# A change to a kernel

A Trainium2 kernel in raw Bass. Each change is traced through the code before it is run; then its result is given, and at the end why.

## The inputs

The reference program's inputs, by name, type and shape:

~~~text
x: float32 [4, 512, 512]
ctx_2048: float32 [4, 64, 512]
mask_BxS2_ik0: int32 [4, 64]
L0_xattn_Wq: float32 [512, 512]
L0_xattn_bq: float32 [512]
L0_xattn_Wk: float32 [512, 512]
L0_xattn_bk: float32 [512]
L0_xattn_Wv: float32 [512, 512]
L0_xattn_bv: float32 [512]
L0_xattn_Wo: float32 [512, 512]
L0_xattn_bo: float32 [512]
L0_xattn_ln_gamma: float32 [512]
L0_xattn_ln_beta: float32 [512]
L0_xattn_residual_scale: float32 []
L0_ffn_router_w: float32 [8, 512]
L0_ffn_down_w: float32 [8, 16, 512]
L0_ffn_up_w: float32 [8, 512, 16]
~~~

## The kernel

This version passes the check below. Parts that the changes do not touch are left out, as marked.

~~~python
from contextlib import ExitStack
import numpy as np
import concourse.bass as bass
from concourse import mybir
ALU = mybir.AluOpType
ACT = mybir.ActivationFunctionType
AX = mybir.AxisListType
F32 = mybir.dt.float32
F32R = mybir.dt.float32r
I32 = mybir.dt.int32
U8 = mybir.dt.uint8
P = 128
NH = 16
E = 8
EPS = 1e-5
RES_SCALE_MAX = 0.3
CLIP = 50.0
LIM = 10000.0
FLT_MAX = float(np.finfo(np.float32).max)
# ... lines 20 to 69 stand in the diff
    HD = H // NH
    EI = up_t.shape[0]
    EXP_I = EI // E
    KC = H // P
    NT = S // P
    NP = NH // 2
    VW = 2 * HD + 2
    FW = EI + E
    SCALE = 1.0 / float(np.sqrt(HD))
    EXP_HI = float(np.exp(np.float64(CLIP)))
# ... lines 80 to 88 stand in the diff
        def sb(name, shape, dt=F32):
            return stack.enter_context(nc.sbuf_tensor(name, shape, dt))
        def sem(name):
            return stack.enter_context(nc.semaphore(name))
        def split(name, shape):
# ... lines 94 to 105 stand in the diff
        dr_flat = dr_raw[:, :, :].rearrange("p k n -> p (k n)")
        vbd = dr_flat[:, 0:NP * VW].rearrange("p (n w) -> p n w", n=NP)
        ctx_words = KC * B * T // 4
        ctx_notnan, ctx_finite = (
            dr_flat[:, i * ctx_words:(i + 1) * ctx_words].bitcast(U8).rearrange("p (k n) -> p k n", k=KC)
            for i in range(2))
        dr_hl = sb("dr_hl", [P, KC, 2, FW], F32R)
        dr_hi, dr_lo = dr_hl[:, :, 0, :], dr_hl[:, :, 1, :]
        up_raw = sb("up_raw", [EI, H])
        up_hi, up_lo = split("up", [EI, H])
        compare = sb("compare", [P, 4, NT * E * E])
        ctx_clean = compare[:, :, :]
        k_hl = sb("k_hl", [P, 2, KC, B * T], F32R)
        kbd = sb("kbd", [P, 2 * KC, 2, 2 * T], F32R)
# ... lines 120 to 130 left out
        ctx_lim = hidden[:, 0:KC * B * T].rearrange("p (k n) -> p k n", k=KC)
        hidt_hi, hidt_lo = split("hidt", [EI, NT, P])
        ident = sb("ident", [P, P])
        least = sb("least", [P, E, E])
        ones_k = sb("ones_k", [33, P], F32R)
        ones_f = sb("ones_f", [33, P])
        bo_raw = hid_out[0:33, :]
        bo_hl = sb("bo_hl", [33, H], F32R)
        bo_hi32 = hidt_hi[0:33, :, :].rearrange("p t n -> p (t n)")
        gamma_bc = sb("gamma_bc", [P, H])
        gamma_rs = gamma_bc
        beta_bc = sb("beta_bc", [P, H])
        bv_bc = sb("bv_bc", [P, H])
        bq_sb = sb("bq_sb", [P, KC])
        bk_sb = sb("bk_sb", [P, KC])
        rs_raw = sb("rs_raw", [P, 1])
        act_first = sb("act_first", [P, 1])
        rs_sb = sb("rs_sb", [P, 1])
        rs_sq = sb("rs_sq", [P, 1])
        mask_sb = sb("mask_sb", [P, B], I32)
# ... lines 151 to 154 left out
        minus_half = sb("minus_half", [P, B * NT])
# ... lines 156 to 175 left out
        diff, beats = (compare[:, i, :].rearrange("p (t e f) -> p t e f", t=NT, e=E) for i in range(2))
        rank = sb("rank", [P, NT, E])
        kept = sb("kept", [P, NT, E])
        lsum = sb("lsum", [P, NT])
        lrec = sb("lrec", [P, NT])
        gate = sb("gate", [P, NT, E])
# ... lines 182 to 190 stand in the diff
        zeroed, ident_ok, half_ok, least_ok, ones_ok = (
            sem("zeroed"), sem("ident_ok"), sem("half_ok"), sem("least_ok"), sem("ones_ok"))
        bo_step, rs_step, mask_step, vones_ok = (
            sem("bo_step"), sem("rs_step"), sem("mask_step"), sem("vones_ok"))
        ctx_part, ctx_ok = sem("ctx_part"), sem("ctx_ok")
        wq_hi_ok, wq_lo_ok, wo_hi_ok, wo_lo_ok, ffn_hi_ok, ffn_lo_ok = [
            sem(n) for n in ("wq_hi_ok", "wq_lo_ok", "wo_hi_ok", "wo_lo_ok", "ffn_hi_ok", "ffn_lo_ok")]
        k_hi_ok, v_ok, kbd_ok, vbd_ok = sem("k_hi_ok"), sem("v_ok"), sem("kbd_ok"), sem("vbd_ok")
        ln_st_ok, ln_mv_ok, ln_ve_ok, ln_rstd_ok, hs_ok = (
            sem("ln_st_ok"), sem("ln_mv_ok"), sem("ln_ve_ok"), sem("ln_rstd_ok"), sem("hs_ok"))
        hst_hi_ok, q_hi_ok = sem("hst_hi_ok"), sem("q_hi_ok")
        exp_ok, probs_ok = sem("exp_ok"), sem("probs_ok")
        rz_ok = sem("rz_ok")
        attt_hi_ok = sem("attt_hi_ok")
        xb_ok = sem("xb_ok")
        d_st_ok, d_mv_ok, d_ve_ok, d_rstd_ok, x1_ok = (
            sem("d_st_ok"), sem("d_mv_ok"), sem("d_ve_ok"), sem("d_rstd_ok"), sem("x1_ok"))
        n_st_ok, n_mv_ok, n_ve_ok, n_rstd_ok, x1n_ok, x1t_hi_ok = (
            sem("n_st_ok"), sem("n_mv_ok"), sem("n_ve_ok"), sem("n_rstd_ok"), sem("x1n_ok"), sem("x1t_hi_ok"))
        tanh_ok, cross_ok, lmax_ok, lsub_ok, lexp_ok = (
            sem("tanh_ok"), sem("cross_ok"), sem("lmax_ok"), sem("lsub_ok"), sem("lexp_ok"))
        diff_ok, beats_ok, rank_ok, kept_ok, lsum_ok, lrec_ok, gate_ok, hid_ok, hidg_ok, hidt_hi_ok = [
            sem(n) for n in ("diff_ok", "beats_ok", "rank_ok", "kept_ok", "lsum_ok", "lrec_ok", "gate_ok",
                             "hid_ok", "hidg_ok", "hidt_hi_ok")]
        block = stack.enter_context(nc.Block())
        def wide(w):
# ... lines 217 to 251 stand in the diff
                n = len(pairs)
                for i, (w, m) in enumerate(pairs):
                    last = pe.matmul(dst, w, m, start=start and i == 0, stop=stop and i == n - 1)
                return last
            def three(hi_w, lo_w, hi_m, lo_m):
                return [(hi_w, hi_m), (hi_w, lo_m), (lo_w, hi_m)]
            def take(ring, part, use, free=mm_free):
                freed = ring.freed(part, use)
                if freed:
                    pe.wait_ge(exp_ok if freed[0] else free, freed[1])
                return ring.bank(part, use)
            def transposes(part, use, src):
                bank = ps_t[take(ring_t, part, use, t_free)]
                for c in range(len(src)):
                    mmi = pe.transpose(bank[:, c * P:(c + 1) * P], src[c], ident[:, :])
                mmi.then_inc(t_full, 1)
            def chunks(buffer, t):
                return [buffer[:, t, c * P:(c + 1) * P] for c in range(KC)]
            def hs_transpose(part, bb, t):
                pe.wait_ge(hs_ok, NT * bb + t + 1)
                transposes(part, f"h{t}", chunks(hs, t))
            def query(part, m):
                k = take(ring_r, part, CHUNK[m])
                if m == 0:
                    pe.wait_ge(t_free, ring_t.count(part, "h3"))
                pairs = []
                for c in range(KC):
# ... lines 279 to 291 stand in the diff
                c, i = p // 2, p % 2
                passes(ps_r[k][:, :],
                       three(kbd[:, c, i, :], kbd[:, KC + c, i, :], q_hi[:, c, :], q_lo[:, c, :])).then_inc(s_full, 1)
            def weigh(b, t, g):
                k = take(ring_v, b, f"v{t}{g}", v_free)
                if t == 0:
                    pe.wait_ge(probs_ok, NP * b + 4 * g + 4)
                for i in range(4):
                    p = 4 * g + i
                    mmi = pe.matmul(ps_v[k][:, i * VW:(i + 1) * VW], probs[:, p, t * P:(t + 1) * P],
                                    vbd[:, p, :], start=True, stop=True)
                mmi.then_inc(v_full, 1)
            def att_transpose(b, t):
                pe.wait_ge(v_free, ring_v.count(b, f"v{t}1"))
                transposes(b, f"c{t}", chunks(att, t))
            def project(b, t):
                pe.wait_ge(t_free, ring_t.count(b, f"c{t}"))
# ... lines 309 to 312 left out
                passes(ps_r[k][:, :], pairs).then_inc(mm_full, 1)
# ... lines 314 to 316 left out
            def down(part, j):
                for t in (2 * j, 2 * j + 1):
                    k = take(ring_v, part, f"f{t}", v_free)
                    pe.wait_ge(t_free, ring_t.count(part, f"n{t}"))
                    both, cross = ps_v[k][:, 0:2 * FW], ps_v[k][:, FW:2 * FW]
                    for c in range(KC):
                        last = c == KC - 1
                        if last:
                            pe.matmul(cross, x1t_lo[:, t, c, :], dr_hi[:, c, :], start=False, stop=False)
                        mmi = pe.matmul(both, x1t_hi[:, t, c, :], dr_hl[:, c, :, :].rearrange("p a n -> p (a n)"),
# ... lines 327 to 329 left out
                    mmi.then_inc(v_full, 1)
# ... lines 331 to 333 left out
            def up(part, t):
                if t % 2 == 0:
                    pe.wait_ge(t_free, ring_t.count(part, f"a{t // 2}"))
                k = take(ring_r, part, f"U{t}")
                passes(ps_r[k][:, :], three(hidt_hi[:, t, :], hidt_lo[:, t, :], up_hi[:, :], up_lo[:, :])
# ... lines 339 to 346 stand in the diff
                scores(b, 2)
# ... lines 348 to 353 stand in the diff
                if experts:
                    down(b, 0)
                pe.wait_ge(mm_free, ring_r.count(b, "q3"))
# ... lines 357 to 364 left out
                if ahead:
                    hs_transpose(b, b + 1, 2)
                    hs_transpose(b, b + 1, 3)
                weigh(b, 1, 0)
                weigh(b, 1, 1)
                if experts:
                    x1n_transpose(b, b - 1, 2)
# ... lines 372 to 381 stand in the diff
                    hid_transpose(b, b - 1, 0)
                weigh(b, 3, 0)
# ... lines 384 to 393 left out
                elif experts:
# ... lines 395 to 397 left out
                project(b, 2)
                project(b, 3)
# ... lines 400 to 427 stand in the diff
            x1n_transpose(AFTER, B - 1, 1)
            down(AFTER, 0)
# ... lines 430 to 439 left out
        def _(act):
            def hi(part, use, dst, done):
                act.wait_ge(t_full, ring_t.count(part, use))
                c = dst.shape[1]
# ... lines 444 to 454 stand in the diff
                               bias=ln_bias[:, bass.ds(tile, 1)], scale=ln_rstd[:, bass.ds(tile, 1)]
                               ).then_inc(hs_ok, 1)
            def x1_norm(bb, t):
                act.wait_ge(n_rstd_ok, 2 * (NT * bb + t + 1))
                act.activation(x1n[:, t, :], xs[:, NT * bb + t, :], ACT.Identity, bias=n_bias[:, t:t + 1],
                               scale=n_rstd[:, t:t + 1]).then_inc(x1n_ok, 1)
            def query_hi(part, m):
                act.wait_ge(mm_full, ring_r.count(part, CHUNK[m]))
                act.activation(q_hi[:, m, :], ps_r[ring_r.bank(part, CHUNK[m])][:, :], ACT.Identity,
                               bias=bq_sb[:, m:m + 1]).then_inc(q_hi_ok, 1)
            def key_hi(m):
                act.wait_ge(mm_full, ring_r.count(BEFORE, f"K{m}"))
                act.activation(k_hl[:, 0, m, :], ps_r[ring_r.bank(BEFORE, f"K{m}")][:, 0:B * T], ACT.Identity,
                               bias=bk_sb[:, m:m + 1]).then_inc(k_hi_ok, 1)
# ... lines 469 to 472 left out
            def hs_hi(part, t):
                hi(part, f"h{t}", hst_hi[:, t, :, :], hst_hi_ok)
# ... lines 475 to 480 left out
            def hidden_tanh(part, j):
                act.wait_ge(v_free, ring_v.count(part, f"f{2 * j + 1}"))
# ... lines 483 to 496 left out
            def step(b, experts=True, ahead=True):
                exp_scores(b, 0)
                exp_scores(b, 1)
                if experts:
                    x1_hi(b, 0)
# ... lines 502 to 509 stand in the diff
                exp_scores(b, 4)
                exp_scores(b, 5)
                exp_scores(b, 6)
                exp_scores(b, 7)
                if ahead:
# ... lines 515 to 521 stand in the diff
                    hs_norm(b + 1, 2)
                    hs_norm(b + 1, 3)
                    hs_hi(b, 2)
                    hs_hi(b, 3)
                if experts:
# ... lines 527 to 539 left out
                if experts:
# ... lines 541 to 543 left out
                att_hi(b, 2)
# ... lines 545 to 593 stand in the diff
            x1_hi(AFTER, 1)
# ... lines 595 to 605 left out
        def _(dve):
# ... lines 607 to 609 left out
            def ln_stats(tiles):
                for t in tiles:
                    dve.bn_stats(ln_st[:, t, :], xs[:, t, :]).then_inc(ln_st_ok, 1)
                for t in tiles:
                    dve.wait_ge(ln_st_ok, t + 1)
                    dve.bn_aggr(ln_mv[:, t, :], ln_st[:, t, :]).then_inc(ln_mv_ok, 1)
                some = slice(tiles[0], tiles[-1] + 1)
                dve.wait_ge(ln_mv_ok, tiles[-1] + 1)
                dve.tensor_scalar(ln_ve[:, some], ln_mv[:, some, 1], EPS, None, ALU.add).then_inc(ln_ve_ok, 1)
                dve.tensor_scalar(ln_nm[:, some], ln_mv[:, some, 0], -1.0, None, ALU.mult).then_inc(ln_ve_ok, 1)
            def lo(part, use, dst, hi_part, hi_ok, n):
# ... lines 621 to 623 left out
                dve.tensor_tensor(dst, src, hi_part.bitcast(F32), ALU.subtract).then_inc(t_free, 1)
            def hs_lo(part, bb, t):
                lo(part, f"h{t}", hst_lo[:, t, :, :], hst_hi[:, t, :, :], hst_hi_ok, NT * bb + t + 1)
# ... lines 627 to 633 left out
            def query_lo(part, bb, m):
                dve.wait_ge(q_hi_ok, KC * bb + m + 1)
                dve.scalar_tensor_tensor(q_lo[:, m, :], ps_r[ring_r.bank(part, CHUNK[m])][:, :], bq_sb[:, m:m + 1],
                                         q_hi[:, m, :].bitcast(F32), ALU.add, ALU.subtract).then_inc(mm_free, 1)
            def key_lo(m):
                dve.wait_ge(k_hi_ok, m + 1)
                dve.scalar_tensor_tensor(k_hl[:, 1, m, :], ps_r[ring_r.bank(BEFORE, f"K{m}")][:, 0:B * T],
# ... lines 641 to 648 stand in the diff
                        src = bank[rows_in, :].rearrange("p (n s d) -> p n s d", s=2, d=HD)[:, :, s, :]
                        bias = bv_bc[rows_in, :].rearrange("p (n s d) -> p n s d", s=2, d=HD)[:, :, s, :]
                        final = (i, s) == (1, 1)
                        if final:
                            dve.wait_ge(v_ok, 3 * (j + 1))
                        dve.tensor_tensor(vbd_all[rows_out, 2 * j + i, :, s * HD:(s + 1) * HD], src, bias, ALU.add
                                          ).then_inc(mm_free if final else v_ok, 1)
# ... lines 656 to 659 left out
            def normalise(b, halves):
                def values_of(half):
                    return ps_v[ring_v.bank(b, f"v{half}")][:, 0:4 * VW].rearrange("p (n w) -> p n w", n=4)
                def reciprocals(half):
                    t, g = int(half[0]), int(half[1])
                    dve.wait_ge(v_full, ring_v.count(b, f"v{half}"))
                    dve.reciprocal(rz[:, t, g, :, :], values_of(half)[:, :, 2 * HD:VW]).then_inc(rz_ok, 1)
                def product(half):
                    t, g = int(half[0]), int(half[1])
                    order = [u[1:] for u in V_STEP if u[0] == "v"]
# ... lines 670 to 680 left out
            def centre(b, tiles):
                bank = {t: ps_r[ring_r.bank(b, f"W{t}")] for t in tiles}
# ... lines 683 to 696 left out
            def residual(bb, tiles, centred):
                n = {t: NT * bb + t + 1 for t in tiles}
                x_tile = {t: xs[:, NT * bb + t, :] for t in tiles}
                dve.wait_ge(xb_ok, NT * bb + NT)
                for t in tiles:
                    dve.wait_ge(mm_free, centred[t])
                    dve.wait_ge(d_rstd_ok, n[t])
                    dve.scalar_tensor_tensor(x_tile[t], cen[:, t, :], d_rstd[:, t:t + 1], x_tile[t], ALU.mult, ALU.add
                                             ).then_inc(x1_ok, 1)
                for t in tiles:
                    hold(x1_ok, n[t])
                    dve.bn_stats(n_st[:, t, :], x_tile[t]).then_inc(n_st_ok, 1)
                for t in tiles:
                    hold(n_st_ok, n[t])
                    dve.bn_aggr(n_mv[:, t, :], n_st[:, t, :]).then_inc(n_mv_ok, 1)
                for t in tiles:
                    dve.wait_ge(n_mv_ok, n[t])
                    dve.tensor_scalar(n_nm[:, t:t + 1], n_mv[:, t, 0:1], -1.0, None, ALU.mult).then_inc(n_ve_ok, 1)
                    dve.tensor_scalar(n_ve[:, t:t + 1], n_mv[:, t, 1:2], EPS, None, ALU.add).then_inc(n_ve_ok, 1)
            def router(part, bb, j):
                n, ts = 2 * bb + j + 1, slice(2 * j, 2 * j + 2)
                for t in (2 * j, 2 * j + 1):
                    bank = ps_v[ring_v.bank(part, f"f{t}")]
# ... lines 720 to 728 left out
            def gating(part, bb, j):
# ... lines 730 to 753 left out
                dve.tensor_tensor(hidg[:, ts, :].rearrange("p t (e i) -> p t e i", e=E),
                                  hid[:, ts, :].rearrange("p t (e i) -> p t e i", e=E),
                                  gate[:, ts, :].unsqueeze(3).broadcast_to([P, 2, E, EXP_I]), ALU.mult
                                  ).then_inc(hidg_ok, 1)
            def finish(part, bb, t):
                dve.wait_ge(mm_full, ring_r.count(part, f"U{t}"))
# ... lines 760 to 766 stand in the diff
                if experts:
                    last_residual(b)
                query_lo(b, b, 2)
                if experts:
# ... lines 771 to 782 stand in the diff
                normalise(b, ["00", "01"])
                if ahead:
                    hs_lo(b, b + 1, 2)
                    hs_lo(b, b + 1, 3)
                normalise(b, ["10", "11"])
                if experts:
                    x1_lo(b, b - 1, 2)
                    x1_lo(b, b - 1, 3)
                if experts:
# ... lines 792 to 808 stand in the diff
                    gating(b, b - 1, 1)
# ... lines 810 to 822 left out
                else:
# ... lines 824 to 827 left out
                    residual(b, (0, 1), {t: ring_r.count(b, f"W{t}") for t in (0, 1)})
                    centre(b, (2,))
# ... lines 830 to 877 stand in the diff
            dve.tensor_copy(ones_k[:, :], ones_f[:, :]).then_inc(ones_ok, 1)
# ... lines 879 to 898 stand in the diff
            x1_lo(AFTER, B - 1, 1)
# ... lines 900 to 915 left out
        def _(pool):
# ... lines 917 to 923 left out
            def add_beta(bb):
                for t in range(NT):
                    xt = xs[:, NT * bb + t, :]
                    pool.tensor_tensor(xt, xt, beta_bc[:, :], ALU.add).then_inc(xb_ok, 1)
# ... lines 928 to 941 left out
            def rivals(part, bb, j):
# ... lines 943 to 945 left out
                pool.wait_ge(v_free, ring_v.count(part, f"f{2 * j + 1}"))
                pool.tensor_tensor(diff[:, ts, :, :], other, mine, ALU.subtract).then_inc(diff_ok, 1)
            def step(b, experts=True, ahead=True):
# ... lines 949 to 951 left out
                if ahead:
                    pool.wait_ge(hs_ok, NT * (b + 2))
                    add_beta(b + 1)
                if experts:
                    rivals(b, b - 1, 1)
                if not experts:
                    ln_power(3, slice(2 * NT, 3 * NT))
                    ln_power(4, slice(3 * NT, B * NT))
# ... lines 960 to 989 stand in the diff
                               ).then_inc(ffn_lo_ok, 1)
# ... lines 991 to 999 stand in the diff
            rivals(AFTER, B - 1, 0)
# ... lines 1001 to 1003 left out
def kernel(x, ctx_2048, mask_BxS2_ik0, L0_xattn_Wq, L0_xattn_bq, L0_xattn_Wk, L0_xattn_bk, L0_xattn_Wv, L0_xattn_bv,
# ... lines 1005 to 1009 left out
    H = x.shape[-1]
# ... lines 1011 to 1035 left out
~~~

## The check

Each version is built for the chip and then run in the instruction-level simulator with its race detector on. The run must end, and the outputs must be finite and agree with the reference within bounds. A version can fail by a data race, a semaphore race, a deadlock, NaN or inf, wrong values, a read of memory that it has not written, or a refusal by the build. The simulator fills memory that was never written with NaN and refuses most reads of bytes that still belong to an earlier tile.

## Change 1, to the kernel above

~~~diff
--- before.py
+++ after.py
@@ -20,50 +20,31 @@
 FLT_MIN = float(np.finfo(np.float32).tiny)
 R_STEP = ["S0", "S1", "S2", "S3", "q2", "q3", "S4", "S5", "S6", "S7", "Q0", "W0", "W1", "Q1", "U0", "U1", "U2", "U3",
           "W2", "W3"]
+R_FIRST = ["S0", "S1", "S2", "S3", "q2", "q3", "V0", "S4", "S5", "S6", "S7", "Q0", "V1", "W0", "W1", "Q1", "W2", "W3"]
+R_LAST = ["S0", "S1", "S2", "S3", "q2", "q3", "S4", "S5", "S6", "S7", "W0", "W1", "U0", "U1", "W2", "W3", "U2", "U3"]
+R_BEFORE = ["K0", "K1", "K2", "K3", "Q0", "Q1"]
 T_STEP = ["n0", "n1", "h0", "h1", "h2", "h3", "n2", "n3", "c0", "c1", "a0", "c2", "c3", "a1"]
 V_STEP = ["f0", "f1", "v00", "v01", "v10", "v11", "v20", "v21", "f2", "f3", "v30", "v31"]
-R_LAST = ["S0", "S1", "S2", "S3", "q2", "q3", "S4", "S5", "S6", "S7", "W0", "W1", "U0", "U1", "W2", "W3", "U2", "U3"]
-R_BEFORE = ["Q0", "Q1", "K0", "K1", "K2", "K3", "V0", "V1"]
-T_BEFORE = ["h0", "h1", "h2", "h3"]
-NEXT, PREVIOUS = "Qh", "nfaU"
 CHUNK = ["Q0", "Q1", "q2", "q3"]
 BEFORE, AFTER = -1, 4
+def steps_of(order, first="", last=""):
+    parts = {b: list(order) for b in range(AFTER)}
+    parts[0] = [u for u in order if u[0] not in first]
+    parts[AFTER - 1] = [u for u in order if u[0] not in last]
+    return parts
 class Ring:
-    def __init__(self, banks, order, before=(), apart="", last=()):
+    def __init__(self, banks, parts, apart=""):
         self.banks = banks
         self.apart = apart
-        steps = range(AFTER)
-        self.parts = {BEFORE: list(before)}
-        for b in steps:
-            self.parts[b] = [u for u in order if not (b == steps[0] and u[0] in PREVIOUS)
-                             and not (b == steps[-1] and u[0] in NEXT)]
-        self.parts[steps[-1]] = list(last) or self.parts[steps[-1]]
-        self.parts[AFTER] = [u for u in order if u[0] in PREVIOUS]
-        self.all = [(part, u) for part, uses in self.parts.items() for u in uses]
+        self.all = [(part, u) for part in sorted(parts) for u in parts[part]]
     def bank(self, part, use):
-        if isinstance(part, int):
-            return self.all.index((part, use)) % self.banks
-        first, second = self.bank(1, use), self.bank(2, use)
-        assert first == second
-        return first
+        return self.all.index((part, use)) % self.banks
     def count(self, part, use):
-        if isinstance(part, int):
-            apart = use[0] == self.apart
-            return sum((u[0] == self.apart) == apart for _, u in self.all[:self.all.index((part, use)) + 1])
-        first, second = self.count(1, use), self.count(2, use)
-        return (part - 1) * (second - first) + first
-    def count_before(self, part, use):
-        if isinstance(part, int):
-            return self.count(part - 1, use)
-        first, second = self.count(0, use), self.count(1, use)
-        return (part - 1) * (second - first) + first
+        apart = use[0] == self.apart
+        return sum((u[0] == self.apart) == apart for _, u in self.all[:self.all.index((part, use)) + 1])
     def freed(self, part, use):
-        if isinstance(part, int):
-            at = self.all.index((part, use)) - self.banks
-            return None if at < 0 else (self.all[at][1][0] == self.apart, self.count(*self.all[at]))
-        (kind, first), (same_kind, second) = self.freed(1, use), self.freed(2, use)
-        assert kind == same_kind
-        return kind, (part - 1) * (second - first) + first
+        at = self.all.index((part, use)) - self.banks
+        return None if at < 0 else (self.all[at][1][0] == self.apart, self.count(*self.all[at]))
 def build(nc, x, ctx_t, mask_t, wq_t, bq, wk_t, bk, wv_t, bv, wo_t, bo, gamma, beta, rs, router_t, down_t, up_t, out):
     B, S, H = x.shape
     T = ctx_t.shape[1] // B
@@ -80,9 +61,11 @@
     EXP_LO = float(np.exp(np.float64(-CLIP)))
     ONE = 1.0 + 1e-8
     assert T * 2 == P and H % P == 0 and S == NT * P and HD == 32 and NT == 4 and EI == P
-    ring_r = Ring(4, R_STEP, R_BEFORE, apart="S", last=R_LAST)
-    ring_t = Ring(2, T_STEP, T_BEFORE)
-    ring_v = Ring(2, V_STEP)
+    ring_r = Ring(4, {BEFORE: R_BEFORE, 0: R_FIRST, 1: R_STEP, 2: R_STEP, 3: R_LAST,
+                      AFTER: [f"U{t}" for t in range(NT)]}, apart="S")
+    ring_t = Ring(2, {BEFORE: ["h0", "h1", "h2", "h3"], **steps_of(T_STEP, "na", "h"),
+                      AFTER: ["n0", "n1", "n2", "n3", "a0", "a1"]})
+    ring_v = Ring(2, {**steps_of(V_STEP, "f"), AFTER: ["f0", "f1", "f2", "f3"]})
     assert B == AFTER
     stack = ExitStack()
     with stack:
@@ -94,12 +77,13 @@
             return sb(name + "_hi", shape, F32R), sb(name + "_lo", shape, F32R)
         xs = sb("xs", [P, B * NT, H])
         stage = sb("stage", [P, 2 * KC, H])
-        wq_raw, wo_raw, probs = stage[:, 0:KC, :], stage[:, KC:, :], stage[:, :, :]
+        wq_raw, probs = stage[:, 0:KC, :], stage[:, :, :]
+        wv_raw, wo_raw = xs[:, 2 * NT:2 * NT + KC, :], xs[:, 3 * NT:3 * NT + KC, :]
         wk = sb("wk", [P, KC, H])
         att, x1n = wk, wk
-        wv = sb("wv", [P, KC, H])
-        hs, cen = wv, wv
-        ctx_sb = wo_raw[:, 0:2, :].rearrange("p a n -> p (a n)").rearrange("p (k n) -> p k n", k=KC)
+        hs = sb("hs", [P, KC, H])
+        cen = hs
+        ctx_sb = stage[:, KC:KC + 2, :].rearrange("p a n -> p (a n)").rearrange("p (k n) -> p k n", k=KC)
         wq_hi, wq_lo = split("wq", [P, KC, H])
         wo_hi, wo_lo = split("wo", [P, KC, H])
         dr_raw = sb("dr_raw", [P, KC, FW])
@@ -182,9 +166,11 @@
         def banks(name, n):
             return [stack.enter_context(nc.psum_tensor(f"{name}{i}", [P, 512], F32)) for i in range(n)]
         ps_r, ps_t, ps_v = banks("ps_r", 4), banks("ps_t", 2), banks("ps_v", 2)
-        x0_in, x0b_in, x1_in, xr_in, ctx_in, wq_in, wk_in, wv_in, wo_in, ffn_in, small_in, mask_in = [
-            sem(n) for n in ("x0_in", "x0b_in", "x1_in", "xr_in", "ctx_in", "wq_in", "wk_in", "wv_in", "wo_in",
-                             "ffn_in", "small_in", "mask_in")]
+        x0_in, x0b_in, x1_in, x2_in, x3_in, ctx_in, wq_in, wk_in, wv_in, wo_in, ffn_in = [
+            sem(n) for n in ("x0_in", "x0b_in", "x1_in", "x2_in", "x3_in", "ctx_in", "wq_in", "wk_in", "wv_in", "wo_in",
+                             "ffn_in")]
+        bqk_in, mask_in, rs_bo_in, bv_in, gamma_in, beta_in = [
+            sem(n) for n in ("bqk_in", "mask_in", "rs_bo_in", "bv_in", "gamma_in", "beta_in")]
         stored = sem("stored")
         mm_full, mm_free, t_full, t_free = sem("mm_full"), sem("mm_free"), sem("t_full"), sem("t_free")
         s_full, v_full, v_free = sem("s_full"), sem("v_full"), sem("v_free")
@@ -217,35 +203,39 @@
             return w.rearrange("(k p) n -> p k n", p=P)
         x_tiles = x.rearrange("b (t p) h -> p (b t) h", p=P)
         out_tiles = out.rearrange("b (t p) h -> p (b t) h", p=P)
-        SMALL = 16 * 8
+        def rows(v, n):
+            return v.rearrange("(a h) -> a h", a=1).broadcast_to([n, H])
         @block.sync
         def _(sp):
+            sp.dma_start(ctx_sb[:, :, :], wide(ctx_t)).then_inc(ctx_in, 16)
             sp.dma_start(xs[:, 0:2, :], x_tiles[:, 0:2, :]).then_inc(x0_in, 16)
+            sp.dma_start(wk[:, :, :], wide(wk_t)).then_inc(wk_in, 16)
             sp.dma_start(xs[:, 2:NT, :], x_tiles[:, 2:NT, :]).then_inc(x0b_in, 16)
             sp.dma_start(wq_raw[:, :, :], wide(wq_t)).then_inc(wq_in, 16)
-            sp.dma_start(ctx_sb[:, :, :], wide(ctx_t)).then_inc(ctx_in, 16)
-            sp.dma_start(wk[:, :, :], wide(wk_t)).then_inc(wk_in, 16)
-            sp.dma_start(xs[:, NT:2 * NT, :], x_tiles[:, NT:2 * NT, :]).then_inc(x1_in, 16)
-            sp.wait_ge(t_full, NT)
-            sp.dma_start(wv[:, :, :], wide(wv_t)).then_inc(wv_in, 16)
-            sp.wait_ge(ctx_ok, 1)
+            sp.dma_start(wv_raw[:, :, :], wide(wv_t)).then_inc(wv_in, 16)
             sp.dma_start(wo_raw[:, :, :], wide(wo_t)).then_inc(wo_in, 16)
+            sp.dma_start(bv_bc[:, :], rows(bv, P)).then_inc(bv_in, 16)
+            sp.wait_ge(ctx_ok, 2)
             sp.dma_start(dr_raw[:, :, 0:EI], wide(down_t)).then_inc(ffn_in, 16)
             sp.dma_start(dr_raw[:, :, EI:FW], wide(router_t)).then_inc(ffn_in, 16)
             sp.dma_start(up_raw[:, :], up_t).then_inc(ffn_in, 16)
-            sp.dma_start(xs[:, 2 * NT:, :], x_tiles[:, 2 * NT:, :]).then_inc(xr_in, 16)
+            sp.dma_start(xs[:, NT:2 * NT, :], x_tiles[:, NT:2 * NT, :]).then_inc(x1_in, 16)
+            sp.dma_start(gamma_bc[:, :], rows(gamma, P)).then_inc(gamma_in, 16)
+            sp.dma_start(beta_bc[:, :], rows(beta, P)).then_inc(beta_in, 16)
+            sp.wait_ge(wo_lo_ok, KC)
+            sp.dma_start(xs[:, 3 * NT:, :], x_tiles[:, 3 * NT:, :]).then_inc(x3_in, 16)
+            sp.wait_ge(mm_full, ring_r.count(0, "V1"))
+            sp.dma_start(xs[:, 2 * NT:3 * NT, :], x_tiles[:, 2 * NT:3 * NT, :]).then_inc(x2_in, 16)
             def store(part, bb):
                 for t in range(NT):
                     sp.wait_ge(mm_free, ring_r.count(part, f"U{t}"))
                     sp.dma_start(out_tiles[:, bass.ds(NT * bb + t, 1), :],
                                  xs[:, bass.ds(NT * bb + t, 1), :]).then_inc(stored, 16)
-            with sp.Fori(1, B - 1, 1) as b:
+            for b in range(1, B - 1):
                 store(b, b - 1)
             store(B - 1, B - 2)
             store(AFTER, B - 1)
             sp.wait_ge(stored, 16 * B * NT)
-        def rows(v, n):
-            return v.rearrange("(a h) -> a h", a=1).broadcast_to([n, H])
         @block.tensor
         def _(pe):
             def passes(dst, pairs, start=True, stop=True):
@@ -279,13 +269,18 @@
                     cols = slice(m * P, (m + 1) * P)
                     pairs += three(wq_hi[:, c, cols], wq_lo[:, c, cols], hst_hi[:, :, c, :], hst_lo[:, :, c, :])
                 passes(ps_r[k][:, :], pairs).then_inc(mm_full, 1)
-            def keys(m):
-                k = take(ring_r, BEFORE, f"K{m}")
-                passes(ps_r[k][:, 0:B * T], [(wk[:, c, m * P:(m + 1) * P], ctx_clean[:, c, :]) for c in range(KC)]
-                       ).then_inc(mm_full, 1)
+            def keys(half):
+                for m in range(KC):
+                    bank = ps_r[ring_r.bank(BEFORE, f"K{m}")]
+                    chunks_in = (2 * half, 2 * half + 1)
+                    mmi = passes(bank[:, 0:B * T],
+                                 [(wk[:, c, m * P:(m + 1) * P], ctx_clean[:, c, :]) for c in chunks_in],
+                                 start=half == 0, stop=half == 1)
+                    if half == 1:
+                        mmi.then_inc(mm_full, 1)
             def values(j):
-                k = take(ring_r, BEFORE, f"V{j}")
-                passes(ps_r[k][:, :], [(ctx_clean[:, c, j * P:(j + 1) * P], wv[:, c, :]) for c in range(KC)]
+                k = take(ring_r, 0, f"V{j}")
+                passes(ps_r[k][:, :], [(ctx_clean[:, c, j * P:(j + 1) * P], wv_raw[:, c, :]) for c in range(KC)]
                        ).then_inc(mm_full, 1)
             def scores(b, p):
                 k = take(ring_r, b, f"S{p}")
@@ -339,8 +334,10 @@
                        ).then_inc(mm_full, 1)
             def step(b, experts=True, ahead=True):
                 pe.wait_ge(kbd_ok, 4 * (b + 1))
+                pe.wait_ge(mm_free, ring_r.count(b - 1, "Q0"))
                 scores(b, 0)
                 scores(b, 1)
+                pe.wait_ge(mm_free, ring_r.count(b - 1, "Q1"))
                 if experts:
                     x1n_transpose(b, b - 1, 0)
                     x1n_transpose(b, b - 1, 1)
@@ -348,6 +345,9 @@
                 scores(b, 3)
                 query(b, 2)
                 query(b, 3)
+                if not experts:
+                    pe.wait_ge(wv_in, 16)
+                    values(0)
                 pe.wait_ge(mm_free, ring_r.count(b, "q2"))
                 scores(b, 4)
                 scores(b, 5)
@@ -372,10 +372,17 @@
                     x1n_transpose(b, b - 1, 3)
                 if ahead:
                     query(b, 0)
+                if not experts:
+                    values(1)
                 att_transpose(b, 0)
                 att_transpose(b, 1)
                 weigh(b, 2, 0)
                 weigh(b, 2, 1)
+                if not experts:
+                    pe.wait_ge(wo_hi_ok, KC)
+                    pe.wait_ge(wo_lo_ok, KC)
+                    pe.wait_ge(bo_step, 3)
+                    pe.wait_ge(ones_ok, 1)
                 project(b, 0)
                 if experts:
                     down(b, 1)
@@ -400,28 +407,24 @@
                 if not ahead:
                     up(b, 2)
                     up(b, 3)
+            pe.wait_ge(wk_in, 16)
+            pe.wait_ge(ctx_ok, 1)
+            keys(0)
             pe.wait_ge(ident_ok, 1)
-            for t in range(NT):
-                hs_transpose(BEFORE, 0, t)
+            hs_transpose(BEFORE, 0, 0)
+            hs_transpose(BEFORE, 0, 1)
+            pe.wait_ge(ctx_ok, 2)
+            keys(1)
+            hs_transpose(BEFORE, 0, 2)
+            hs_transpose(BEFORE, 0, 3)
             pe.wait_ge(wq_hi_ok, KC)
             pe.wait_ge(wq_lo_ok, KC)
             for m in range(2):
                 query(BEFORE, m)
-            pe.wait_ge(ctx_ok, 1)
-            pe.wait_ge(wk_in, 16)
-            for m in range(KC):
-                keys(m)
-            pe.wait_ge(wv_in, 16)
-            for j in range(2):
-                values(j)
-            pe.wait_ge(wo_hi_ok, KC)
-            pe.wait_ge(wo_lo_ok, KC)
-            pe.wait_ge(bo_step, 3)
-            pe.wait_ge(ones_ok, 1)
             step(0, experts=False)
             pe.wait_ge(ffn_hi_ok, 2)
             pe.wait_ge(ffn_lo_ok, 2)
-            with pe.Fori(1, B - 1, 1) as b:
+            for b in range(1, B - 1):
                 step(b)
             step(B - 1, ahead=False)
             x1n_transpose(AFTER, B - 1, 0)
@@ -444,11 +447,11 @@
                 act.copy(dst, ps_t[ring_t.bank(part, use)][:, 0:c * P].rearrange("p (c n) -> p c n", c=c)
                          ).then_inc(done, 1)
             def hs_norm(bb, t):
-                if isinstance(bb, int) and bb == 0:
+                if bb == 0:
                     act.wait_ge(ln_rstd_ok, 2 * (t // 2) + 2)
                 else:
-                    act.wait_ge(ln_rstd_ok, 6 if isinstance(bb, int) and bb == 1 else 10)
-                if not (isinstance(bb, int) and bb < 2):
+                    act.wait_ge(ln_rstd_ok, 4 + 2 * bb)
+                if bb >= 2:
                     act.wait_ge(x1_ok, NT * (bb - 2) + t + 1)
                 tile = NT * bb + t
                 act.activation(hs[:, t, :], xs[:, bass.ds(tile, 1), :], ACT.Identity,
@@ -502,8 +505,19 @@
                     x1_hi(b, 1)
                 exp_scores(b, 2)
                 exp_scores(b, 3)
+                if not experts:
+                    act.wait_ge(wo_in, 16)
+                    wo_high(0)
+                    wo_high(1)
                 query_hi(b, 2)
+                if not experts:
+                    wo_high(2)
+                    wo_high(3)
                 query_hi(b, 3)
+                if not experts:
+                    act.wait_ge(ffn_in, 48)
+                    act.copy(dr_hi[:, :, :], dr_raw[:, :, :]).then_inc(ffn_hi_ok, 1)
+                    act.copy(up_hi[:, :], up_raw[:, :]).then_inc(ffn_hi_ok, 1)
                 if ahead:
                     hs_norm(b + 1, 0)
                     hs_norm(b + 1, 1)
@@ -515,7 +529,7 @@
                     hs_hi(b, 0)
                     hs_hi(b, 1)
                 if not experts:
-                    act.wait_ge(mm_free, ring_r.count(BEFORE, "V1"))
+                    act.wait_ge(mm_free, ring_r.count(0, "V0"))
                     act.wait_ge(ffn_lo_ok, 1)
                     value_copy(0)
                 if ahead:
@@ -545,49 +559,48 @@
                 att_hi(b, 3)
                 if ahead:
                     act.wait_ge(v_full, ring_v.count(b, "v31"))
+                    if not experts:
+                        act.wait_ge(mm_free, ring_r.count(0, "V1"))
                     value_copy(b + 1)
                     query_hi(b, 1)
                 if experts:
                     hid_hi(b, 1)
                 x1_norm(b, 0)
                 x1_norm(b, 1)
+            def wo_high(c):
+                act.copy(wo_hi[:, c, :], wo_raw[:, c, :]).then_inc(wo_hi_ok, 1)
             act.wait_ge(rs_step, 1)
             act.activation(act_first[:, :], exp_min[:, :], ACT.Exp)
+            act.dma_start(bk_sb[:, :], bk).then_inc(bqk_in, 16)
+            act.dma_start(bq_sb[:, :], bq).then_inc(bqk_in, 16)
+            for half in range(2):
+                act.dma_start(mask_sb[half * T:(half + 1) * T, :], mask_t).then_inc(mask_in, 16)
+            act.dma_start(rs_raw[:, :], rs.broadcast_to([P, 1])).then_inc(rs_bo_in, 16)
+            act.dma_start(bo_raw[0:1, :], rows(bo, 1)).then_inc(rs_bo_in, 16)
+            act.dma_start(bo_raw[32:33, :], rows(bo, 1)).then_inc(rs_bo_in, 16)
             hs_norm(0, 0)
             hs_norm(0, 1)
             hs_hi(BEFORE, 0)
+            hs_hi(BEFORE, 1)
             hs_norm(0, 2)
-            hs_hi(BEFORE, 1)
             hs_norm(0, 3)
+            act.wait_ge(wq_in, 16)
+            for c in range(KC):
+                act.copy(wq_hi[:, c, :], wq_raw[:, c, :]).then_inc(wq_hi_ok, 1)
             hs_hi(BEFORE, 2)
             hs_hi(BEFORE, 3)
-            act.dma_start(bq_sb[:, :], bq).then_inc(small_in, 16)
-            act.dma_start(bk_sb[:, :], bk).then_inc(small_in, 16)
-            act.dma_start(rs_raw[:, :], rs.broadcast_to([P, 1])).then_inc(small_in, 16)
-            act.dma_start(bo_raw[0:1, :], rows(bo, 1)).then_inc(small_in, 16)
-            act.dma_start(bo_raw[32:33, :], rows(bo, 1)).then_inc(small_in, 16)
-            for half in range(2):
-                act.dma_start(mask_sb[half * T:(half + 1) * T, :], mask_t).then_inc(mask_in, 16)
-            act.dma_start(gamma_bc[:, :], rows(gamma, P)).then_inc(small_in, 16)
-            act.dma_start(beta_bc[:, :], rows(beta, P)).then_inc(small_in, 16)
-            act.dma_start(bv_bc[:, :], rows(bv, P)).then_inc(small_in, 16)
-            act.wait_ge(small_in, SMALL)
-            for m in range(2):
-                query_hi(BEFORE, m)
-            act.wait_ge(wo_in, 16)
-            for c in range(KC):
-                act.copy(wo_hi[:, c, :], wo_raw[:, c, :]).then_inc(wo_hi_ok, 1)
-                key_hi(c)
-            act.wait_ge(ffn_in, 48)
-            act.copy(dr_hi[:, :, :], dr_raw[:, :, :]).then_inc(ffn_hi_ok, 1)
+            act.wait_ge(bqk_in, 32)
+            for m in range(KC):
+                key_hi(m)
+            query_hi(BEFORE, 0)
             act.wait_ge(zeroed, 7)
             act.wait_ge(mm_free, ring_r.count(BEFORE, "K3"))
             key_blocks(0)
-            act.copy(up_hi[:, :], up_raw[:, :]).then_inc(ffn_hi_ok, 1)
+            query_hi(BEFORE, 1)
             act.wait_ge(wq_lo_ok, KC)
-            act.wait_ge(wo_lo_ok, KC)
+            act.wait_ge(ctx_ok, 2)
             step(0, experts=False)
-            with act.Fori(1, B - 1, 1) as b:
+            for b in range(1, B - 1):
                 step(b)
             step(B - 1, ahead=False)
             x1_hi(AFTER, 0)
@@ -641,8 +654,8 @@
                                          bk_sb[:, m:m + 1], k_hl[:, 0, m, :].bitcast(F32), ALU.add, ALU.subtract
                                          ).then_inc(mm_free, 1)
             def value_blocks(j):
-                bank = ps_r[ring_r.bank(BEFORE, f"V{j}")]
-                dve.wait_ge(mm_full, ring_r.count(BEFORE, f"V{j}"))
+                bank = ps_r[ring_r.bank(0, f"V{j}")]
+                dve.wait_ge(mm_full, ring_r.count(0, f"V{j}"))
                 for i in range(2):
                     for s in range(2):
                         rows_in, rows_out = slice(i * T, (i + 1) * T), slice(s * T, (s + 1) * T)
@@ -760,7 +773,7 @@
                 xt = xs[:, NT * bb + t, :]
                 dve.tensor_tensor(xt, ps_r[ring_r.bank(part, f"U{t}")][:, :], xt, ALU.add).then_inc(mm_free, 1)
             def last_residual(part):
-                residual(part - 1, (2, 3), {t: ring_r.count_before(part, f"W{t}") for t in (2, 3)})
+                residual(part - 1, (2, 3), {t: ring_r.count(part - 1, f"W{t}") for t in (2, 3)})
             def step(b, experts=True, ahead=True):
                 for p in range(4):
                     clip(b, p)
@@ -771,12 +784,19 @@
                     x1_lo(b, b - 1, 0)
                     x1_lo(b, b - 1, 1)
                 query_lo(b, b, 3)
+                if not experts:
+                    dve.wait_ge(bv_in, 16)
+                    dve.wait_ge(vones_ok, 2)
+                    value_blocks(0)
                 clip(b, 4)
                 clip(b, 5)
                 if experts:
                     router(b, b - 1, 0)
                 clip(b, 6)
                 clip(b, 7)
+                if not experts:
+                    dve.wait_ge(gamma_in, 16)
+                    dve.tensor_scalar(gamma_rs[:, :], gamma_bc[:, :], rs_sb[:, :], None, ALU.mult).then_inc(rs_step, 1)
                 if ahead:
                     hs_lo(b, b + 1, 0)
                     hs_lo(b, b + 1, 1)
@@ -792,17 +812,21 @@
                     gating(b, b - 1, 0)
                 if ahead:
                     query_lo(b, b + 1, 0)
+                if not experts:
+                    value_blocks(1)
                 att_lo(b, 0)
                 att_lo(b, 1)
                 if not experts:
-                    dve.wait_ge(xr_in, 16)
+                    dve.wait_ge(x2_in, 16)
                     ln_stats(range(2 * NT, 3 * NT))
                 normalise(b, ["20", "21"])
                 if experts:
                     router(b, b - 1, 1)
                     hid_lo(b, b - 1, 0)
                 else:
+                    dve.wait_ge(x3_in, 16)
                     ln_stats(range(3 * NT, B * NT))
+                    dve.wait_ge(rs_step, 5)
                 centre(b, (0,))
                 normalise(b, ["30", "31"])
                 if experts:
@@ -830,48 +854,50 @@
                     centre(b, (3,))
             dve.memset(exp_min[:, :], EXP_LO).then_inc(rs_step, 1)
             dve.memset(eps_sb[:, :], EPS).then_inc(rs_step, 1)
-            dve.wait_ge(x0_in, 16)
-            ln_stats(range(2))
-            dve.wait_ge(x0b_in, 16)
-            ln_stats(range(2, NT))
             def wq_low(c):
                 dve.wait_ge(wq_hi_ok, c + 1)
                 dve.tensor_tensor(wq_lo[:, c, :], wq_raw[:, c, :], wq_hi[:, c, :].bitcast(F32), ALU.subtract
                                   ).then_inc(wq_lo_ok, 1)
-            dve.wait_ge(wq_in, 16)
+            def clean(half):
+                cs, n = slice(2 * half, 2 * half + 2), 4 * half
+                dve.tensor_scalar(ctx_finite[:, cs, :], ctx_sb[:, cs, :], 0.0, 0.0, ALU.mult, ALU.is_equal
+                                  ).then_inc(ctx_part, 1)
+                dve.tensor_scalar(ctx_lim[:, cs, :], ctx_sb[:, cs, :], -LIM, LIM, ALU.max, ALU.min
+                                  ).then_inc(ctx_part, 1)
+                dve.tensor_tensor(ctx_notnan[:, cs, :], ctx_sb[:, cs, :], ctx_sb[:, cs, :], ALU.is_equal
+                                  ).then_inc(ctx_part, 1)
+                dve.wait_ge(ctx_part, n + 3)
+                dve.copy_predicated(ctx_clean[:, cs, :], ctx_notnan[:, cs, :], ctx_lim[:, cs, :]).then_inc(ctx_part, 1)
+                dve.wait_ge(ctx_part, n + 4)
+                dve.copy_predicated(ctx_clean[:, cs, :], ctx_finite[:, cs, :], ctx_sb[:, cs, :]).then_inc(ctx_ok, 1)
+            dve.wait_ge(ctx_in, 16)
+            dve.wait_ge(zeroed, 1)
+            clean(0)
+            dve.wait_ge(x0_in, 16)
+            ln_stats(range(2))
+            clean(1)
+            dve.wait_ge(x0b_in, 16)
+            ln_stats(range(2, NT))
+            hs_lo(BEFORE, 0, 0)
+            hs_lo(BEFORE, 0, 1)
             for c in range(KC):
-                dve.tensor_copy(wq_hi[:, c, :], wq_raw[:, c, :]).then_inc(wq_hi_ok, 1)
-            wq_low(0)
-            wq_low(1)
-            hs_lo(BEFORE, 0, 0)
-            wq_low(2)
-            hs_lo(BEFORE, 0, 1)
-            wq_low(3)
+                wq_low(c)
             hs_lo(BEFORE, 0, 2)
             hs_lo(BEFORE, 0, 3)
-            dve.wait_ge(ctx_in, 16)
-            dve.tensor_scalar(ctx_lim[:, :, :], ctx_sb[:, :, :], -LIM, LIM, ALU.max, ALU.min).then_inc(ctx_part, 1)
-            dve.tensor_tensor(ctx_notnan[:, :, :], ctx_sb[:, :, :], ctx_sb[:, :, :], ALU.is_equal
-                              ).then_inc(ctx_part, 1)
-            dve.tensor_scalar(ctx_finite[:, :, :], ctx_sb[:, :, :], 0.0, 0.0, ALU.mult, ALU.is_equal
-                              ).then_inc(ctx_part, 1)
-            dve.wait_ge(zeroed, 3)
-            dve.wait_ge(ctx_part, 3)
-            dve.copy_predicated(ctx_clean[:, :, :], ctx_notnan[:, :, :], ctx_lim[:, :, :]).then_inc(ctx_part, 1)
-            dve.wait_ge(ctx_part, 4)
-            dve.copy_predicated(ctx_clean[:, :, :], ctx_finite[:, :, :], ctx_sb[:, :, :]).then_inc(ctx_ok, 1)
-            dve.wait_ge(small_in, SMALL)
+            dve.wait_ge(bqk_in, 32)
+            for m in range(KC):
+                key_lo(m)
             query_lo(BEFORE, 0, 0)
-            dve.tensor_scalar(rs_sb[:, :], rs_raw[:, :], 0.0, RES_SCALE_MAX, ALU.max, ALU.min).then_inc(rs_step, 1)
-            dve.wait_ge(rs_step, 3)
-            dve.tensor_scalar(rs_sq[:, :], rs_sb[:, :], rs_sb[:, :], None, ALU.mult).then_inc(rs_step, 1)
-            dve.tensor_scalar(gamma_rs[:, :], gamma_bc[:, :], rs_sb[:, :], None, ALU.mult).then_inc(rs_step, 1)
-            query_lo(BEFORE, 0, 1)
             dve.wait_ge(mask_in, 32)
             dve.tensor_scalar(attend[:, :], mask_sb[:, :], 0.5, None, ALU.is_gt).then_inc(mask_step, 1)
             dve.wait_ge(mask_step, 1)
             dve.tensor_scalar(exp_max[:, :], attend[:, :], EXP_HI - EXP_LO, EXP_LO, ALU.mult, ALU.add
                               ).then_inc(mask_step, 1)
+            query_lo(BEFORE, 0, 1)
+            dve.wait_ge(rs_bo_in, 48)
+            dve.tensor_scalar(rs_sb[:, :], rs_raw[:, :], 0.0, RES_SCALE_MAX, ALU.max, ALU.min).then_inc(rs_step, 1)
+            dve.wait_ge(rs_step, 3)
+            dve.tensor_scalar(rs_sq[:, :], rs_sb[:, :], rs_sb[:, :], None, ALU.mult).then_inc(rs_step, 1)
             dve.wait_ge(zeroed, 5)
             dve.tensor_copy(bo_hl[0:1, :], bo_raw[0:1, :]).then_inc(bo_step, 1)
             dve.tensor_copy(bo_hi32[32:33, :], bo_raw[32:33, :]).then_inc(bo_step, 1)
@@ -879,20 +905,11 @@
             dve.wait_ge(bo_step, 2)
             dve.tensor_tensor(bo_hl[32:33, :], bo_raw[32:33, :], bo_hi32[32:33, :].bitcast(F32), ALU.subtract
                               ).then_inc(bo_step, 1)
-            for c in range(KC):
-                dve.wait_ge(wo_hi_ok, c + 1)
-                dve.tensor_tensor(wo_lo[:, c, :], wo_raw[:, c, :], wo_hi[:, c, :].bitcast(F32), ALU.subtract
-                                  ).then_inc(wo_lo_ok, 1)
-                key_lo(c)
             dve.wait_ge(x1_in, 16)
             ln_stats(range(NT, 2 * NT))
-            dve.wait_ge(vones_ok, 2)
-            for j in range(2):
-                value_blocks(j)
             dve.wait_ge(mask_step, 2)
-            dve.wait_ge(rs_step, 5)
             step(0, experts=False)
-            with dve.Fori(1, B - 1, 1) as b:
+            for b in range(1, B - 1):
                 step(b)
             step(B - 1, ahead=False)
             x1_lo(AFTER, B - 1, 0)
@@ -960,30 +977,30 @@
                 residual_powers(b, (0, 1))
                 x1_powers(b, (0, 1))
                 residual_powers(b, (2, 3))
-            pool.memset(minus_half[:, :], -0.5).then_inc(half_ok, 1)
+            pool.memset(ctx_clean[:, :, :], 0.0).then_inc(zeroed, 1)
             pool.memset(ident[:, :], 0.0).then_inc(zeroed, 1)
             pool.memset(least[:, :, :], -FLT_MIN).then_inc(zeroed, 1)
-            pool.memset(ctx_clean[:, :, :], 0.0).then_inc(zeroed, 1)
             pool.wait_ge(zeroed, 3)
             pool.affine_select(out=ident[:, :], in_=ident[:, :], compare_op=ALU.not_equal, fill=1.0, base=0,
                                pattern=[[-1, P]], channel_multiplier=1).then_inc(ident_ok, 1)
+            pool.affine_select(out=least[:, :, :], in_=least[:, :, :], compare_op=ALU.is_gt, fill=0.0, base=0,
+                               pattern=[[1, E], [-1, E]], channel_multiplier=0).then_inc(least_ok, 1)
+            pool.memset(minus_half[:, :], -0.5).then_inc(half_ok, 1)
+            pool.memset(ones_f[:, :], 1.0).then_inc(zeroed, 1)
+            pool.memset(bo_hl[:, :].bitcast(F32), 0.0).then_inc(zeroed, 1)
+            pool.memset(kbd[:, :, :, :].bitcast(F32), 0.0).then_inc(zeroed, 1)
             pool.wait_ge(half_ok, 1)
             ln_power(0, slice(0, 2))
             ln_power(1, slice(2, NT))
-            pool.affine_select(out=least[:, :, :], in_=least[:, :, :], compare_op=ALU.is_gt, fill=0.0, base=0,
-                               pattern=[[1, E], [-1, E]], channel_multiplier=0).then_inc(least_ok, 1)
-            pool.memset(ones_f[:, :], 1.0).then_inc(zeroed, 1)
-            pool.memset(bo_hl[:, :].bitcast(F32), 0.0).then_inc(zeroed, 1)
-            pool.memset(kbd[:, :, :, :].bitcast(F32), 0.0).then_inc(zeroed, 1)
             pool.memset(vbd_all[:, :, :, :], 0.0).then_inc(zeroed, 1)
             pool.wait_ge(zeroed, 7)
             for s in range(2):
                 pool.memset(vbd_all[s * T:(s + 1) * T, :, :, 2 * HD + s], ONE).then_inc(vones_ok, 1)
-            pool.wait_ge(vones_ok, 2)
-            pool.wait_ge(small_in, SMALL)
-            pool.wait_ge(hs_ok, NT)
-            add_beta(0)
             ln_power(2, slice(NT, 2 * NT))
+            for c in range(KC):
+                pool.wait_ge(wo_hi_ok, c + 1)
+                pool.tensor_tensor(wo_lo[:, c, :], wo_raw[:, c, :], wo_hi[:, c, :].bitcast(F32), ALU.subtract
+                                   ).then_inc(wo_lo_ok, 1)
             pool.wait_ge(ffn_in, 48)
             pool.wait_ge(ffn_hi_ok, 1)
             pool.tensor_tensor(dr_lo[:, :, :], dr_raw[:, :, :], dr_hi[:, :, :].bitcast(F32), ALU.subtract
@@ -991,9 +1008,12 @@
             pool.wait_ge(ffn_hi_ok, 2)
             pool.tensor_tensor(up_lo[:, :], up_raw[:, :], up_hi[:, :].bitcast(F32), ALU.subtract
                                ).then_inc(ffn_lo_ok, 1)
+            pool.wait_ge(beta_in, 16)
+            pool.wait_ge(hs_ok, NT)
+            add_beta(0)
             pool.wait_ge(least_ok, 1)
             step(0, experts=False)
-            with pool.Fori(1, B - 1, 1) as b:
+            for b in range(1, B - 1):
                 step(b)
             step(B - 1, ahead=False)
             x1_powers(B - 1, (2, 3))
~~~

### Trace

1. The diff, hunk by hunk.
- Rings: `R_FIRST` puts V0 and V1 into step 0; `R_BEFORE` becomes K0..K3, Q0, Q1; `Ring` takes explicit parts.
- Buffers: `wv_raw` and `wo_raw` alias `xs` tiles 8..11 and 12..15; `hs` takes the place of `wv`, so space is unchanged; `ctx_sb` stays in `stage[:, 4:6]`.
- Semaphores: `small_in` splits into `bqk_in`, `rs_bo_in`, `bv_in`, `gamma_in`, `beta_in`; `xr_in` into `x2_in`, `x3_in`.
- SP: loads reordered, with new waits on `ctx_ok`, `wo_lo_ok`, `mm_full`.
- PE: `keys` runs in two halves; `values` moves into step 0; waits added on Q0 and Q1.
- ACT: `wq_hi` copies arrive, the `wo_hi` and ffn copies move into step 0, small DMAs move first.
- DVE: `clean` in halves; `value_blocks` and `gamma_rs` move into step 0.
- Pool: memsets reordered, `wo_lo` arrives, `add_beta(0)` moves later.
- `Fori` loops become Python loops.

2. Ring r by hand. Banks: K0..K3 0..3, Q0 0, Q1 1, S0..S3 2,3,0,1, q2 2, q3 3, V0 0, S4..S7 1,2,3,0, Q0 1, V1 2, W0 3, W1 0, Q1 1, W2 2, W3 3. Non-S counts: K 1..4, Q0 5, Q1 6, q2 7, q3 8, V0 9, Q0 10, V1 11, W0 12, W1 13, Q1 14, W2 15, W3 16.
PE issue order of `mm_full` increments matches up to W0. DVE frees in the order key_lo x4, query_lo 0..3, value_blocks(0), query_lo(1,0), value_blocks(1), centre 0; this matches as well. S7 waits on V0 (9) and W2 on V1 (11), both produced earlier in DVE's stream. The printed order of ring t stays h0..h3, and the AFTER lists equal the old filter.

3. `keys` halves. Four groups stay open in banks 0..3; the transposes between the halves go to `ps_t`. The Trainium skill, page "PSUM — Partial Sum Buffer", states that a first matmul clears bits only in its own bank, so the partial sums survive. `keys(0)` reads chunks 0,1 after `ctx_ok` 1, and `keys(1)` follows `ctx_ok` 2. `key_hi` waits on `mm_full` m+1, which only half 1 raises.

4. `clean`. Counts: half 0 raises `ctx_part` to 3, then 4; half 1 to 7, then 8, equal to `n + 3` and `n + 4` with n = 4. `zeroed` 1 is now the `ctx_clean` memset, first on Pool. The ffn DMAs overwrite `dr_raw`, which holds the masks, only after `sp.wait_ge(ctx_ok, 2)`. `probs` overwrites `stage` after ACT's `wq_lo_ok` KC and `ctx_ok` 2.

5. The `xs` aliases. Readers of `wo_raw`: `wo_high` on ACT and the Pool subtract, which waits `wo_hi_ok` c+1; the x3 load waits `wo_lo_ok` 4 and so follows both. `wv_raw` is read by `values(0)` and `values(1)`; the x2 load waits `mm_full` 11, the V1 count. `ln_stats` on tiles 8..11 and 12..15 wait `x2_in` and `x3_in`. No cycle arises: `values(1)` precedes `att_transpose`, and DVE needs x2 only after `att_lo`.

6. Deadlock in the prologue? DVE waits `x1_in` before step 0; SP issues that load after `ctx_ok` 2 only. Pool: `ln_power(2)`, then `wo_hi_ok`, which ACT raises after `exp_scores(0, 0..3)`; these need `kbd_ok` and PE, not Pool. `hs_norm(1, 0)` waits `ln_rstd_ok` 6, produced by `ln_power(2)` ahead of the `wo` loop. For bb = 2 the wait falls from 10 to 8; `ln_power(3)` covers tiles 8..11 and gives 8, and bb = 3 waits 10. ACT's `ffn_lo_ok` 1 needs the Pool `wo_lo` loop and `ffn_hi_ok` 1, both fed earlier in ACT's stream. `wq_low` waits `wq_hi_ok`, which ACT raises after `hs_norm(0, 3)`, fed by the earlier `ln_stats(range(2, NT))`. The wait graph closes.

7. `rs_step`. Increments: two memsets (2), `rs_sb` (3), `rs_sq` (4), `gamma_rs` (5), all on DVE. The read of `rs_sb` for `gamma_rs` follows `wait_ge(rs_step, 3)`, and `centre` follows `wait_ge(rs_step, 5)`. `zeroed` 5 is still `bo_hl` and 7 still `vbd_all`.

8. Does `dr_raw` get overwritten too early as `vbd`? ACT's `value_copy(0)` follows `ffn_lo_ok` 1, the Pool read of `dr_raw`, which itself waits for the ACT read through `ffn_hi_ok` 1. `value_copy(0)` waits V0, which fills `vbd_all` batches 0,1; `value_copy(1)` additionally waits V1. `value_blocks(0)` waits `bv_in` and `vones_ok` 2.

9. The moved small DMAs. `bo_raw = hid_out[0:33, :]` and `ctx_lim = hidden[:, 0:KC * B * T]`. The definitions of `hid_out` and `hidden` are left out, so whether they share bytes is not shown. In the old code the `bo_raw` DMAs and the `ctx_lim` accesses also had no printed order between them, which speaks against an overlap. The `vbd_all` definition is left out too; its memset on Pool carries no wait on `ctx_ok`.

10. `add_beta(0)` against `hs_norm`. It waits `hs_ok` 4, so ACT's reads of tiles 0..3 are complete. Now ACT's `hs_norm(1, ·)` can raise `hs_ok` further, all from one engine, which is harmless. `residual(0)` waits `xb_ok` 4. `add_beta(1)` waits `hs_ok` 8.

11. `hs_norm(1, 0)` overwrites `hs[:, 0]`, read by the h0 transpose; ACT's `hs_hi(BEFORE, ·)` waited `t_full` earlier. `att` aliases `wk`: `normalise` follows clips of scores that follow the keys. `q_hi[:, 2]` is written after `mm_full` 7.

12. Scores against `q_lo`. `scores(0, 0)` and `scores(0, 1)` read chunk 0, after the new wait on Q0 (5); `scores(0, 2)` reads chunk 1 after Q1 (6). `kbd_ok` 4 follows `key_blocks(0)`, which waits K3 (4) and `zeroed` 7.

13. `query(BEFORE, 0)` takes bank 0 after K0's `mm_free` 1, from `key_lo(0)`. DVE reaches it after `hs_lo(BEFORE, 0, 3)`, needing `hs_hi` 3 and PE's h3, issued before. `key_lo` waits `k_hi_ok`, so ACT and DVE never share a bank at once.

14. `mask_sb`, `exp_max`, `exp_min`: `mask_in` 32 and `mask_step` 2 precede step 0. `bqk_in` 32 and `rs_bo_in` 48 are full counts. `ffn_in` 48 counts three DMAs. The Trainium skill, page "DMA: Bandwidth & Descriptors", warns against partial counts on a shared semaphore, and none is used.

15. `values(j)` reads `ctx_clean`, which aliases `compare` with `diff` and `beats`. Pool's first `rivals` comes in step 1 behind `v_free` for f1, whose matmuls PE issues after `values(1)`; matmuls complete in order. `ctx_lim` in `hidden` is reused only from step 1. `hs_norm(2, t)` in step 1 overwrites `hs`/`cen` behind `x1_ok` t+1.

16. Weighing. Every printed wait finds its increment, and each new alias has an ordering line. The riskiest new access is the x2 load over `wv_raw`, closed by `sp.wait_ge(mm_full, ring_r.count(0, "V1"))`. Remaining risk lies in the left-out buffer definitions and in the many moved waits; if it fails, a data race is likeliest. The forecast is a pass.

Verdict before the run: it passes the check (chance of passing: 62 in 100).

### Result

The version failed with a data race.

~~~text
RaceCondition: Serialization hazard (Pool instruction with Q7 core 0 writing SBUF partitions 64-79 then Pool instruction with Q7 core 4 writing SBUF partitions 64-79): the earlier instruction is Pool instruction #21 and engine Pool is only synchronized with Pool instructions through #19 when the current instruction issues; two Q7 cores both reading, or both writing, the same 16 SBUF partitions at the same time can corrupt data and hang the Pool engine (seen on trn2 hardware). Make the Pool engine wait for the earlier instruction's completion before it issues the current one.
Earlier instruction:
I-2958 :  PL Memset out=[dt.float32@vbd_all_set+135233:[[2112, 64], [66, 32]]] mode=Const constant=1065353216  update:S[vones_ok]++1
Current instruction:
I-2960 :  PL TensorTensor wait:S[ln_ve_ok]>=6 out=[dt.float32@ln_rstd_set+4:[[16, 128], [1, 4]]] in=[dt.float32@ln_ve_set+4:[[16, 128], [1, 4]], dt.float32@minus_half_set+4:[[16, 128], [1, 4]]] op=AluOpType.pow  update:S[ln_rstd_ok]++1
~~~

## Trying a fix

The earlier instruction is the second `ONE` memset. Its offset 135233 is 64 * 2112 + 65, so s = 1, partitions 64-127. Q7 cores count from the start partition of the operand, so core 0 writes 64-79. The current instruction is `ln_power(2, slice(NT, 2 * NT))`: it starts at partition 0, so core 4 writes 64-79. Its wait `ln_ve_ok` 6 concerns DVE. Pool is synchronized through #19, consistent with `pool.wait_ge(zeroed, 7)`, which precedes both `ONE` memsets; nothing covers #21. The change deleted `pool.wait_ge(vones_ok, 2)` together with the old place of `add_beta(0)`. A repair must supply the completion of both memsets before Pool's next full-height instruction. That point is before `ln_power(2, ...)`; a wait at the moved `add_beta(0)` would be too late. No other printed Pool instruction starts above partition 0.

~~~diff
--- before.py
+++ after.py
@@ -997,4 +997,5 @@
             for s in range(2):
                 pool.memset(vbd_all[s * T:(s + 1) * T, :, :, 2 * HD + s], ONE).then_inc(vones_ok, 1)
+            pool.wait_ge(vones_ok, 2)
             ln_power(2, slice(NT, 2 * NT))
             for c in range(KC):
~~~

The wait counts exactly the two memset increments, both issued earlier on Pool, so it cannot deadlock, and it orders every later Pool instruction after the shifted one. The s = 0 memset starts at partition 0, and both memsets give partitions 64-79 to no second core. DVE's own wait on `vones_ok` 2 is unaffected. Recounting the rings and aliases shows no second fault. The remaining risk is a race that the first one hid, in the left-out definitions or step bodies; a pass is likelier. Chance of passing: 76 in 100.

The patched version passed the check.

The run confirms that waiting for `vones_ok` 2 before `ln_power(2, slice(NT, 2 * NT))` removes the reported overlap and that no second fault shows in the check; the patched version was not run on a chip. The patch cures the fault. It gives up only the overlap between the two `ONE` memsets and the Pool instructions behind them; the later `add_beta(0)` and the rest of the change stay. The try asks for the completion of both memsets, but only the s = 1 memset shifts the cores; the s = 0 memset gives partitions 0-63 to the same cores as a full-height instruction does. The wait still has to count 2, since a count of 1 does not show that the s = 1 memset is complete.

## Why change 1 failed

The rule comes from the message: two Q7 cores must not both write, or both read, the same 16 partitions at once, even in different tensors. The Trainium skill, page "GPSIMD Engine Reference", agrees that consecutive Pool instructions form no barrier between cores.

Before the change, the deleted wait stood between these memsets and the full-height work behind them, `add_beta(0)` first. The message reports corruption and hangs on trn2 hardware; this kernel was not run on a chip.

The trace in hindsight. No step visited the Pool prologue for what the change removed. Step 1 recorded only "Pool: memsets reordered, `wo_lo` arrives, `add_beta(0)` moves later" and did not list the deleted wait. Step 8 treated `vones_ok` only as DVE's wait before `value_blocks(0)`, and step 6 looked at `ln_power(2)` only for deadlock. A wait of Pool on its own semaphore, with no data dependence after it, called for the question of what it protected. The definition of `ln_power` is left out, but the diff shows a memset that starts at partition 64 followed at once by another Pool instruction.

Step 6 also says that `exp_scores(0, 0..3)` need "`kbd_ok` and PE, not Pool". That is false as written: `key_blocks(0)`, which step 12 names behind `kbd_ok`, comes after ACT's `act.wait_ge(zeroed, 7)`, and Pool raises `zeroed`. Pool does so before its `wo_lo` loop, so no cycle follows.

Step 7's counts hold, for `rs_step` and for `zeroed`. Step 16's forecast of a pass is the false conclusion, although its fallback, a data race, names the right kind. Its "each new alias has an ordering line" is not what failed: it weighed aliases and the waits that are present, not the removed one. The hazard it ranked first, the x2 load, was not the reported one, and the patched version passed with that load unchanged.

To carry over. When Pool instructions are reordered or a Pool wait on Pool's own semaphore is dropped, check every instruction whose partition range does not start at 0 against the Pool instructions before and after it. Where different cores would both write, or both read, the same 16 partitions, a completion wait or an explicit drain must stand between them even when they touch different tensors.
